# A change to a kernel

A Trainium2 kernel in raw Bass. Each change is traced through the code before it is run; then its result is given, and at the end why.

## The inputs

From the reference program:

~~~python
kernel_name = 'mk_adaln_d2_jaxref_r8_3477c4'
~~~

The reference program's inputs, by name, type and shape:

~~~text
L0_attn_x: float32 [8, 512, 128]
L0_attn_Wq: float32 [128, 128]
L0_attn_bq: float32 [128]
L0_attn_Wk: float32 [128, 128]
L0_attn_bk: float32 [128]
L0_attn_Wv: float32 [128, 128]
L0_attn_bv: float32 [128]
L0_attn_Wo: float32 [128, 128]
L0_attn_bo: float32 [128]
L0_attn_conv_w: float32 [8, 1, 3]
L0_attn_conv_b: float32 [8]
L0_ffn_g1: float32 [128]
L0_ffn_be1: float32 [128]
L0_ffn_mix_w: float32 [128, 128]
L0_ffn_mix_b: float32 [128]
L0_ffn_g2: float32 [128]
L0_ffn_be2: float32 [128]
L0_ffn_router_w: float32 [128, 8]
L0_ffn_w1: float32 [8, 128, 512]
L0_ffn_b1: float32 [8, 512]
L0_ffn_w2: float32 [8, 512, 128]
L0_ffn_b2: float32 [8, 128]
L0_c: float32 [8, 128]
L0_wmod: float32 [128, 768]
L1_attn_in_proj_w: float32 [512, 128]
L1_attn_conv_w: float32 [256, 1, 4]
L1_attn_conv_b: float32 [256]
L1_attn_x_proj_w: float32 [288, 256]
L1_attn_dt_proj_w: float32 [256, 256]
L1_attn_dt_proj_b: float32 [256]
L1_attn_A_log: float32 [256, 16]
L1_attn_D: float32 [256]
L1_attn_out_proj_w: float32 [128, 256]
L1_ffn_router_w: float32 [128, 8]
L1_ffn_router_b: float32 [8]
L1_ffn_w_c_fc: float32 [8, 128, 512]
L1_ffn_b_c_fc: float32 [8, 1, 512]
L1_ffn_w_gate: float32 [8, 128, 512]
L1_ffn_b_gate: float32 [8, 1, 512]
L1_ffn_w_c_proj: float32 [8, 512, 128]
L1_ffn_b_c_proj: float32 [8, 1, 128]
L1_c: float32 [8, 128]
L1_wmod: float32 [128, 768]
~~~

## The kernel

This version passes the check below. Parts that the changes do not touch are left out, as marked.

~~~python
from contextlib import ExitStack
import numpy as np
import concourse.bass as bass
from concourse import mybir
from concourse.alu_op_type import AluOpType as ALU
F32, BF16, F16, I32, U32 = mybir.dt.float32, mybir.dt.bfloat16, mybir.dt.float16, mybir.dt.int32, mybir.dt.uint32
ACT = mybir.ActivationFunctionType
AX = mybir.AxisListType
B, S, D = 8, 512, 128
P = 128
NT = S // P
HEADS, HD = 8, 16
TOPK = int(S * 0.2)
# ... lines 14 to 23 left out
LN_EPS = 1e-5
BIG = 1e30
Q_PART = (0, 0, 0, 1, 1, 1, 2, 2)
K_PART = (0, 1, 2, 0, 1, 2, 0, 1)
# ... lines 28 to 37 stand in the diff
MIDDLE = (WIN_LO + WIN_HI) / 2.0
FULL = (TOPK + 7) // 8
class Signal:
    def __init__(self, sem, per, unit, lag, fresh):
        self.sem, self.per, self.unit, self.lag = sem, per, unit, lag
        self.when, self.fresh = [], fresh
    def up(self, ins):
        ins.then_inc(self.sem, self.unit)
        self.fresh.append(self)
        return ins
    def at(self, b, i=0):
        assert b * self.per + i >= 0
        return self.sem, (b * self.per + i + 1) * self.unit
# ... lines 51 to 53 left out
    def all(self, b):
        return self.at(b, self.per - 1)
# ... lines 56 to 58 left out
    def up(self, ins):
        ins.then_inc(self.sem, 1)
        self.n += 1
        return self.n
    def settle(self):
        self.eng.wait_ge(self.sem, self.n)
# ... lines 65 to 67 left out
def emit(nc, ctx, A, out):
    sb = lambda name, shape, dt=F32: ctx.enter_context(nc.sbuf_tensor(name, shape, dt))
    ps = lambda name, shape, dt=F32: ctx.enter_context(nc.psum_tensor(name, shape, dt))
# ... lines 71 to 73 left out
    def sig(name, per=1, unit=1, lag=None):
        one = Signal(sem(name), per, unit, lag or (0.1 if unit == 1 else 2.8), fresh)
        signals[one.sem.name] = one
        return one
    od, oa = Own(dve, sem("dve")), Own(act, sem("act"))
    s_rare = sem("rare")
# ... lines 80 to 82 left out
    fold = sb("fold", [P, 32])
    zero_bf = sb("zero_bf", [P, S], BF16)
    iota_rev = sb("iota_rev", [P, NT, E])
    halfs = sb("halfs", [P, TILES])
    minus_big = sb("minus_big", [P, P], BF16)
    ones_col = sb("ones_col", [P, 1])
# ... lines 89 to 101 left out
    wts = {n: sb("w_" + n, shape) for n, shape in EARLY + LATER}
# ... lines 103 to 131 left out
    class Space:
        def __init__(self, name, norms):
            self.nrm = sb(name + "_nrm", [P, NT, D])
            self.stats = sb(name + "_stats", [P, NT, 6]); self.mv = sb(name + "_mv", [P, NT, 2])
            self.rstd = sb(name + "_rstd", [P, NT]); self.vpe = sb(name + "_vpe", [P, NT])
            self.hT = sb(name + "_hT", [P, S])
# ... lines 138 to 140 left out
            self.var, self.rooted = sig(name + "_var", norms), sig(name + "_rooted", norms)
            self.normal, self.turned = sig(name + "_normal", norms * NT), sig(name + "_turned", norms)
            self.normed = sig(name + "_normed", norms)
    att, rest = Space("att", 1), Space("rest", 5)
# ... lines 145 to 151 stand in the diff
    parts, parts2 = both_parts[:, 0], both_parts[:, 1]
    ctx_ = both_parts[:].rearrange("p a b t -> p (a b t)").bitcast(F32)[:, 0:2 * S].rearrange("p (a t) -> p a t", a=2)
    qk = sb("qk", [P, 2, HEADS, S], BF16)
    qs, ks = qk[:, 0], qk[:, 1]
    Vp = sb("Vp", [P, NT, HEADS, 32])
    Qpad = sb("Qpad", [P, NT, HEADS, 4, HD], BF16)
    gsum = sb("gsum", [P, S])
    wmask = sb("wmask", [P, TILES, S], BF16)
    zs = [z16[:].rearrange("p i t -> p (i t)").bitcast(F32)[:, n * S:(n + 1) * S] for n in range(6)]
# ... lines 161 to 170 stand in the diff
    mx, nmx, rsum, rrec = (sb(n, [P, NT, HEADS]) for n in ("mx", "nmx", "rsum", "rrec"))
    rexp = sb("rexp", [P, HEADS, 32]); och = sb("och", [P, 2, P])
    k_ps, q_ps, v_ps, kt, qt = sig("k_ps"), sig("q_ps"), sig("v_ps"), sig("kt"), sig("qt")
# ... lines 174 to 183 stand in the diff
    scored, emph, expd = sig("scored", TILES), sig("emph", TILES), sig("expd", TILES)
    pturned, carried, mixed = sig("pturned", TILES), sig("carried", TILES), sig("mixed", TILES)
    shared, shareT, chosen, divided = sig("shared", NT), sig("shareT", NT), sig("chosen", NT), sig("divided", NT)
    proj_ps, projected, outT, attended = sig("proj_ps"), sig("projected"), sig("outT"), sig("attended")
# ... lines 188 to 197 left out
    at_f = sb("at_f", [P, PICKS, E]); beyond = sb("beyond", [P, PICKS], I32)
# ... lines 199 to 211 left out
    rowsB = rest.hT[0:NS]
# ... lines 213 to 230 left out
    def sp_setup():
# ... lines 232 to 234 left out
        xin[0].up(sp.dma_start(xr[0][:], A["x"][0].rearrange("(j p) d -> p j d", p=P)))
# ... lines 236 to 244 left out
    def pool_setup():
        built.up(pool.memset(ident[:], 0.0)); pool.wait_ge(*built.at(0, 0))
        built.up(pool.affine_select(out=ident[:], in_=ident[:], compare_op=ALU.not_equal, fill=1.0, base=0,
                                    pattern=[[-1, P]], channel_multiplier=1))
# ... lines 249 to 251 left out
        built.up(pool.affine_select(out=ob, in_=ob, compare_op=ALU.is_ge, fill=0.0, base=0,
                                    pattern=[[-HD, HEADS], [0, HD]], channel_multiplier=1)); pool.wait_ge(*built.at(0, 4))
        built.up(pool.affine_select(out=ob, in_=ob, compare_op=ALU.is_ge, fill=0.0, base=HD - 1,
                                    pattern=[[HD, HEADS], [0, HD]], channel_multiplier=-1))
        built.up(pool.memset(zero_bf[:], 0.0))
        built.up(pool.memset(ones_col[:], 1.0))
        built.up(pool.memset(minus_big[:], 0.0)); pool.wait_ge(*built.at(0, 8))
        built.up(pool.affine_select(out=minus_big[:], in_=minus_big[:], compare_op=ALU.not_equal, fill=-BIG, base=0,
                                    pattern=[[-1, P]], channel_multiplier=1))
        built.up(pool.memset(fold[:], 0.0)); pool.wait_ge(*built.at(0, 10))
        ff = fold[:].rearrange("p (h d) -> p h d", d=HD)
# ... lines 263 to 269 left out
        built.up(pool.affine_select(out=upto[:], in_=upto[:], compare_op=ALU.is_ge, fill=0.0, base=0,
# ... lines 271 to 284 left out
    def pe_setup():
        pe.wait_ge(*loaded.all(0))
        pe.wait_ge(*siluc.at(0, 0))
        for l in range(2):
            for j in range(6):
                mm = pe.matmul(att.bank[l][:, j * B:(j + 1) * B], wmod[:, l, j * P:(j + 1) * P], wts["cT"][:, l, :], start=True, stop=True)
            modp.up(mm)
        bop.up(pe.matmul(att.bank[3][:, 0:1], wts["Wo"][:], wts["bv"][:], start=True, stop=True))
    def dve_setup():
        for n in range(8 * FULL):
            cleared.up(dve.memset(places[:, n:n + 1], float(n + 1)))
        for e in range(E):
            cleared.up(dve.memset(iota_rev[:, :, e:e + 1], float(E - e)))
            cleared.up(dve.memset(base[:, :, e:e + 1], float(CAP * e - 1)))
        for tz in (Vp, Qpad, pool_pad, xpad[0], xpad[1], rexp, cmid):
# ... lines 300 to 303 left out
        for l in range(2):
            dve.wait_ge(*modp.at(0, l))
            od.up(dve.tensor_copy(modT[l][:], att.bank[l][:, 0:6 * B].rearrange("p (j b) -> p b j", b=B))); od.settle()
# ... lines 307 to 309 left out
            od.up(dve.tensor_scalar(sgn[:], modT[l][:], 0.0, 2.0, ALU.is_ge, ALU.mult)); od.settle()
            od.up(dve.tensor_scalar(sgn[:], sgn[:], 1.0, None, ALU.subtract)); od.settle()
# ... lines 312 to 317 left out
        od.up(dve.tensor_tensor(bo2[:], att.bank[3][:, 0:1], wts["bo"][:], ALU.add)); od.settle()
# ... lines 319 to 321 left out
    def dve_late():
        gbs.up(dve.tensor_scalar(gbh[:], modT[1][:, :, 5], 0.5, None, ALU.mult))
        dve.wait_ge(*turnedP.at(0))
        gbs.up(dve.tensor_tensor(gbb[:], modT[1][:, :, 5:6].broadcast_to([P, B, E]),
                                 rest.bank[0][:, 0:E].rearrange("p (a e) -> p a e", a=1).broadcast_to([P, B, E]), ALU.mult))
# ... lines 327 to 331 left out
    def pe_norm(w, b, k):
        for j in range(NT):
            yield w.normal.at(b, k * NT + j)
            pe.wait_ge(*w.normal.at(b, k * NT + j))
            mm = pe.transpose(in_tiles(w.bank[0])[:, j, :], w.nrm[:, j, :], ident[:])
        w.turned.up(mm)
        yield 1.32
    def act_norm(w, b, k, scale, shift, dst):
        yield w.turned.at(b, k)
        act.wait_ge(*w.turned.at(b, k))
        w.normed.up(act.activation(dst[:], w.bank[0][:], ACT.Identity, bias=shift, scale=scale))
        yield 0.81
    def dve_norm(w, b, k, src):
        for j in range(NT):
            od.up(dve.bn_stats(w.stats[:, j, :], src[:, j, :]))
            yield 0.26
        od.settle()
        for j in range(NT):
            od.up(dve.bn_aggr(w.mv[:, j, :], w.stats[:, j, :]))
            yield 0.13
        od.settle()
        w.var.up(dve.tensor_scalar(w.vpe[:], w.mv[:, :, 1], LN_EPS, None, ALU.add))
        yield 0.21
        yield w.rooted.at(b, k)
        dve.wait_ge(*w.rooted.at(b, k))
        for j in range(NT):
            w.normal.up(dve.tensor_scalar(w.nrm[:, j, :], src[:, j, :], w.mv[:, j, 0:1], w.rstd[:, j:j + 1],
                                          ALU.subtract, ALU.mult))
            yield 0.36
    def pool_norm(w, b, k):
        yield w.var.at(b, k)
        pool.wait_ge(*w.var.at(b, k))
        w.rooted.up(pool.tensor_tensor(w.rstd[:], w.vpe[:], halfs[:, 0:NT], ALU.pow))
        yield 1.06
    def dve_split(src, dst, res, last):
        od.up(dve.tensor_copy(dst[:, 0, :], src)); od.settle()
        od.up(dve.tensor_tensor(res, src, dst[:, 0, :], ALU.subtract)); od.settle()
        od.up(dve.tensor_copy(dst[:, 1, :], res)); od.settle()
        last.up(dve.tensor_tensor(dst[:, 2, :], res, dst[:, 1, :], ALU.subtract))
# ... lines 371 to 382 left out
    def sp_stack(b):
# ... lines 384 to 402 left out
        yield below.all(b)
        sp.wait_ge(*below.all(b))
        yield from sp_stack_k()
    def pe_prepare(b):
        bk = att.bank
        yield from pe_norm(att, b, 0)
        yield att.normed.at(b)
        pe.wait_ge(*att.normed.at(b))
        k_ps.up(pe.matmul(bk[0][:], wts["Wk"][:], att.hT[:], start=True, stop=True))
        yield 1.09
        q_ps.up(pe.matmul(bk[1][:], wts["Wq"][:], att.hT[:], start=True, stop=True))
        yield 1.09
        for j in range(NT):
            mm = pe.matmul(bk[2][:, j * P:(j + 1) * P], att.hT[:, j * P:(j + 1) * P], wts["Wv"][:], start=True, stop=True)
        v_ps.up(mm)
        yield 1.32
        yield centred.at(b)
        pe.wait_ge(*centred.at(b))
        for j in range(NT):
            mm = pe.transpose(in_tiles(bk[0])[:, j, :], in_tiles(att.c[1])[:, j, :], ident[:])
# ... lines 423 to 426 left out
        for j in range(NT):
            mm = pe.matmul(bk[3][:, 0:P], att.nrm[:, j, :], att.nrm[:, j, :], start=j == 0, stop=j == NT - 1)
# ... lines 429 to 443 left out
        for j in range(NT):
            mm = pe.matmul(bk[3][:, 0:TILES].rearrange("p (h j) -> p h j", j=NT)[:, :, j], att.c[0][:, j * P:(j + 1) * P], heads,
# ... lines 446 to 450 left out
    def act_prepare(b):
        bk, mod = att.bank, modT[0][:, b]
        yield from act_norm(att, b, 0, mod[:, 1:2], mod[:, 0:1], att.hT)
        yield k_ps.at(b)
        act.wait_ge(*k_ps.at(b))
        kt.up(act.activation(KT[:], bk[0][:], ACT.Identity, bias=wts["bk"][:]))
# ... lines 457 to 459 left out
        qt.up(act.activation(QT[:], bk[1][:], ACT.Identity, bias=wts["bq"][:], scale=SCALE))
        yield 0.73
        yield kturned.at(b)
        act.wait_ge(*kturned.at(b))
# ... lines 464 to 479 stand in the diff
        yield 0.72
        od.up(dve.tensor_scalar(km[:], km[:], -1.0 / S, None, ALU.mult)); od.settle()
        yield 0.19
        centred.up(dve.tensor_scalar(c1[:], KT[:], km[:], None, ALU.add))
# ... lines 484 to 511 left out
        lens.up(dve.tensor_scalar(row_ms[:], bk[3][:, 0:TILES], (S * W_LO) ** 2 / S, 2.0 ** -40, ALU.mult, ALU.max))
# ... lines 513 to 516 left out
        qres = c0[:].rearrange("p (j h d) -> p j h d", j=NT, d=HD)
        for j in range(NT):
            od.up(dve.tensor_copy(Qpad[:, j, :, 0], qrow[:, j]))
            yield 0.26
        od.settle()
        for j in range(NT):
            qread.up(dve.tensor_tensor(qres[:, j], qrow[:, j], Qpad[:, j, :, 0], ALU.subtract))
            yield 0.26
        yield qread.all(b)
        dve.wait_ge(*qread.all(b))
        od.settle()
        for j in range(NT):
            od.up(dve.tensor_copy(Qpad[:, j, :, 1], qres[:, j]))
# ... lines 530 to 596 stand in the diff
            od.up(dve.tensor_scalar(over, c, WIN_HI + 0.5, None, ALU.is_gt))
            yield 0.26
            od.up(dve.tensor_scalar(under, c, WIN_LO - 0.5, None, ALU.is_lt))
            yield 0.22
            od.settle()
            if last:
# ... lines 603 to 611 stand in the diff
                yield 0.22
                od.up(dve.tensor_tensor(v["tn"], v["tn"], t, ALU.add)); od.settle()
# ... lines 614 to 626 stand in the diff
            od.up(dve.copy_predicated(t, over, v["tn"])); od.settle()
# ... lines 628 to 668 stand in the diff
        if g:
            yield folded.at(b, g - 1)
            act.wait_ge(*folded.at(b, g - 1))
        summed.up(act.activation(gsum[:], sums[:], ACT.Copy))
        yield 0.64
    def dve_rare(ins, n):
# ... lines 675 to 731 stand in the diff
                            n = dve_rare(dve.match_replace(general[:], best[u][:, 8 * r:8 * r + 8], general[:], -BIG), n)
# ... lines 733 to 743 stand in the diff
            if lo <= i - 1 < hi:
                yield masked.at(b, i - 1)
                pool.wait_ge(*masked.at(b, i - 1))
                weighed.up(pool.tensor_scalar(wmask[:, i - 1, :], wmask[:, i - 1, :], W_HI - W_LO, W_LO, ALU.mult, ALU.add))
                yield 0.67
    def dve_guess(b):
        for w, n, v in ((lo_tc, 0, -30.0), (lo_tc, 1, float(S)), (hi_tc, 0, 30.0), (hi_tc, 1, 0.0)):
            od.up(dve.memset(w[:, n, :], v))
        aim.up(dve.memset(tc[:, 0, :], GUESS))
        yield 0.3
    def pe_rescale(b):
        yield pooled.at(b)
        pe.wait_ge(*pooled.at(b))
        pool_ps.up(pe.matmul(att.bank[0][:], ones_block[:], att.c[0][:], start=True, stop=True))
        yield 1.09
    def act_rescale(b):
        yield pool_ps.at(b)
        act.wait_ge(*pool_ps.at(b))
        padded.up(act.activation(pool_pad[:, 1:S + 1], att.bank[0][:], ACT.Copy))
        yield 0.64
    def dve_rescale(b):
        c0, c1, c2 = att.c
        cw = wts["attn_cw"]
        for g in range(GROUPS):
            yield keyed.at(b, g)
            dve.wait_ge(*keyed.at(b, g))
# ... lines 770 to 782 left out
        od.up(dve.tensor_tensor(c1[:], KT[:], c2[:], ALU.mult)); od.settle()
# ... lines 784 to 786 left out
    lbank, tbank, obank = att.bank[0:2], att.bank[2], att.bank[3]
# ... lines 788 to 797 left out
    def pe_softmax(b):
        yield stacked.at(b, 13)
        pe.wait_ge(*stacked.at(b, 13))
        for i in range(TILES + 4):
            if i < TILES:
# ... lines 803 to 808 left out
            if 0 <= i - 3 < TILES:
# ... lines 810 to 821 left out
            if 0 <= i - 1 < TILES:
# ... lines 823 to 834 left out
    def act_softmax(b):
        for i in range(TILES + 4):
            if 0 <= i - 1 < TILES:
# ... lines 838 to 841 left out
                oa.up(act.activation(nmx[:, j, h:h + 1], mx[:, j, h:h + 1], ACT.Copy, scale=-1.0)); oa.settle()
# ... lines 843 to 846 left out
                expd.up(act.activation(prob[u], tsc[u], ACT.Exp, bias=nmx[:, j, h:h + 1], accum_out=rsum[:, j, h:h + 1]))
                yield 0.88
            if 0 <= i - 2 < TILES:
# ... lines 850 to 855 left out
                carried.up(act.activation(pT[n % 2], in_tiles(tbank), ACT.Copy))
                yield 0.53
    def dve_softmax(b):
        for i in range(TILES + 4):
            if i < TILES:
# ... lines 861 to 866 left out
                emph.up(dve.tensor_tensor_reduce(tsc[u], lbank[u][:], wmask[:, h * NT + j, :], 1.0 / W_LO, -BIG, ALU.mult,
                                                 ALU.max, mx[:, j, h:h + 1]))
                yield 0.74
            if i >= 3 and (i - 3) % HEADS == HEADS - 1:
# ... lines 871 to 876 left out
                od.up(dve.reciprocal(rrec[:, j], rsum[:, j])); od.settle()
                yield 0.23
                shared.up(dve.tensor_copy(rexp[:, :, 0:HD], rrec[:, j].rearrange("p (h a) -> p h a", a=1).broadcast_to([P, HEADS, HD])))
# ... lines 880 to 891 left out
    def pe_project(b):
        bk = att.bank
# ... lines 894 to 901 left out
        for j in range(NT):
            mm = pe.transpose(in_tiles(bk[1])[:, j, :], in_tiles(att.c[0])[:, j, :], ident[:])
        outT.up(mm)
        yield 1.32
    def act_project(b):
        yield proj_ps.at(b)
        act.wait_ge(*proj_ps.at(b))
        projected.up(act.activation(att.c[0][:], att.bank[0][:], ACT.Identity, bias=gbo[:, b:b + 1], scale=modT[0][:, b, 2:3]))
        yield 0.82
    def dve_project(b):
        yield outT.at(b)
        dve.wait_ge(*outT.at(b))
        attended.up(dve.tensor_tensor(xr[b % 3][:], xr[b % 3][:], in_tiles(att.bank[1]), ALU.add))
# ... lines 915 to 924 left out
    def dve_add(b, n):
        yield turned_back.at(b, 2 + n)
        dve.wait_ge(*turned_back.at(b, 2 + n))
        added.up(dve.tensor_tensor(xr[b % 3][:], xr[b % 3][:], in_tiles(rest.bank[1]), ALU.add))
        yield 0.72
    def dve_split_stacked(src, last):
        od.up(dve.tensor_copy(cpart[:], src)); od.settle()
        od.up(dve.tensor_tensor(cres[:], src, cpart[:], ALU.subtract)); od.settle()
        od.up(dve.tensor_copy(cmid[:], cres[:])); od.settle()
        od.up(dve.tensor_copy(cpart[32:64], cmid[32:64]))
        last.up(dve.tensor_tensor(cpart[64:96], cres[64:96], cmid[64:96], ALU.subtract))
# ... lines 936 to 939 left out
    def bcast(v):
        return v[:].rearrange("p (j a) -> p j a", a=1).broadcast_to([P, NT, E])
    def dve_first_max(src, oh, vmax, scratch):
        od.up(dve.tensor_reduce(vmax[:], src[:], AX.X, ALU.max)); od.settle()
        od.up(dve.tensor_tensor(scratch[:], src[:], bcast(vmax), ALU.is_equal)); od.settle()
        od.up(dve.tensor_tensor(scratch[:], scratch[:], iota_rev[:], ALU.mult)); od.settle()
        od.up(dve.tensor_reduce(sv["m"][:], scratch[:], AX.X, ALU.max)); od.settle()
        od.up(dve.tensor_tensor(oh[:], scratch[:], bcast(sv["m"]), ALU.is_equal)); od.settle()
    def pe_router(name):
        for j in range(NT):
            mm = pe.matmul(rest.bank[2][:, j * E:(j + 1) * E], rest.hT[:, j * P:(j + 1) * P], wts[name][:], start=True, stop=True)
# ... lines 951 to 998 left out
    def dve_mixture0(b):
        bk, (c0, c1, c2) = rest.bank, rest.c
        yield attended.at(b)
        dve.wait_ge(*attended.at(b))
# ... lines 1003 to 1202 left out
        softe.up(act.activation(e, e, ACT.Exp, scale=-1.0))
# ... lines 1204 to 1406 left out
        for n, bank in enumerate((bk[0], bk[1], bk[3])):
# ... lines 1408 to 1419 left out
        for n, bank in enumerate((bk[0], bk[1], bk[3])):
# ... lines 1421 to 1425 left out
    def dve_mixture1(b):
# ... lines 1427 to 1430 left out
        yield from dve_norm(rest, b, 4, xr[b % 3])
        yield lg_ps.at(b, 1)
        dve.wait_ge(*lg_ps.at(b, 1))
        od.up(dve.tensor_tensor(sm["lg"][:], logits, wts["router1_b"][:].rearrange("p (a e) -> p a e", a=1).broadcast_to([P, NT, E]), ALU.add)); od.settle()
# ... lines 1435 to 1443 left out
        expl.up(dve.tensor_tensor(sv["s"][:], sv["v2"][:], sv["v1"][:], ALU.subtract))
# ... lines 1445 to 1447 left out
        at = bk[1][:, 0:PICKS * E].rearrange("p (m e) -> p m e", e=E)
        od.up(dve.scalar_tensor_tensor(at_f[:], at, float(CAP), oh12[:], ALU.is_gt, ALU.mult)); od.settle()
        yield 0.25
        with nc.allow_low_precision(reason="whole numbers"):
            od.up(dve.tensor_reduce(beyond[:], at_f[:], AX.X, ALU.add)); od.settle()
            yield 0.27
        od.up(dve.scalar_tensor_tensor(at_f[:], at, float(CAP), base[:], ALU.min, ALU.add)); od.settle()
# ... lines 1455 to 1457 left out
        with nc.allow_low_precision(reason="whole numbers"):
            routed.up(dve.tensor_reduce(slot[:], at_f[:], AX.X, ALU.add))
# ... lines 1460 to 1464 left out
        routed.up(dve.copy_predicated(goes[:], beyond[:], spare[:]))
# ... lines 1466 to 1470 left out
        od.up(dve.reciprocal(sv["p1"][:], sv["s"][:])); od.settle()
# ... lines 1472 to 1474 left out
    def pool_mixture1(b):
        yield from pool_norm(rest, b, 4)
# ... lines 1477 to 1481 left out
        for m in range(PICKS):
            sent_in.up(pool.indirect_dma_start(slots, bass.IndirectOffsetOnAxis(ap=goes[:, m:m + 1], axis=0),
                                               rest.nrm[:, m % NT, :], None))
# ... lines 1485 to 1532 left out
    def act_experts1(b):
# ... lines 1534 to 1536 left out
        for n in range(STEPS1):
            if n < n_all:
# ... lines 1539 to 1543 left out
                kept1.up(act.activation(hid[n % 2], bk[n % 2][:, 0:CAP], ACT.Identity, bias=wts["bfcT"][:, n:n + 1]))
                yield 0.36
            if n >= 4 and (n - 4) % FC == 0 and (n - 4) // FC < E:
# ... lines 1547 to 1552 left out
                tanhs.up(act.activation(acts[e % 2], prods[e % 2], ACT.Tanh, scale=0.5))
                yield 0.62
            if n >= 8 and (n - 8) % FC == 0 and (n - 8) // FC < E:
# ... lines 1556 to 1558 left out
                resd.up(act.activation(resT[:, e * CAP:(e + 1) * CAP], bk[2 + e % 2][:, 0:CAP], ACT.Identity,
                                       bias=gbb[:, b, e:e + 1], scale=gbh[:, b:b + 1]))
                yield 0.38
        for n in range(3):
# ... lines 1563 to 1565 left out
            if n < 2:
                res_rows.up(act.activation(rowsS[:, 4 * n:4 * n + 4, :], in_tiles(bk[n]), ACT.Copy))
                yield 0.62
            else:
                oa.up(act.activation(rowsS[:, 8, :], bk[n][:, 0:P], ACT.Copy))
                yield 0.32
                res_rows.up(act.activation(rowsS[0:SLOTS - 9 * P, 9, :], bk[n][0:SLOTS - 9 * P, P:2 * P], ACT.Copy))
# ... lines 1573 to 1592 left out
    def dve_finish(b):
        yield fetched.all(b)
        dve.wait_ge(*fetched.all(b))
        x = xr[b % 3]
# ... lines 1597 to 1609 left out
    def sp_finish(b):
# ... lines 1611 to 1616 left out
        sent.up(sp.dma_start(out[b].rearrange("(j p) d -> p j d", p=P), xr[b % 3][:]))
        yield 0.45
    def sp_rows():
        for b in range(1, B):
# ... lines 1621 to 1623 left out
            xin[b % 3].up(sp.dma_start(xr[b % 3][:], A["x"][b].rearrange("(j p) d -> p j d", p=P)))
# ... lines 1625 to 1641 left out
    every = range(B)
    def pe_attention():
        for b in every:
            yield from pe_prepare(b)
            yield from pe_rescale(b)
            yield from pe_softmax(b)
            yield from pe_project(b)
# ... lines 1649 to 1656 stand in the diff
    def dve_attention():
# ... lines 1658 to 1668 stand in the diff
    def sp_attention():
        for b in every:
            yield from sp_stack(b)
    def pe_refills():
        for b in every:
            yield stacked.at(b, 10)
# ... lines 1675 to 1698 stand in the diff
                yield from pool_choice(b, g)
    def pe_rest():
        yield late.all(0)
        pe.wait_ge(*late.all(0))
# ... lines 1703 to 1706 left out
        for b in every:
# ... lines 1708 to 1713 left out
    def act_rest():
        yield late.all(0)
        act.wait_ge(*late.all(0))
        for b in every:
# ... lines 1718 to 1723 left out
    def dve_rest():
# ... lines 1725 to 1729 left out
        for b in every:
# ... lines 1731 to 1736 left out
    def pool_rest():
        pool_one_hots()
        yield 20.0
        for b in every:
            for k in range(3):
                yield from pool_norm(rest, b, k)
# ... lines 1743 to 1746 left out
    def dve_finishes():
        for b in every:
            yield from dve_finish(b)
    def pool_finishes():
        for b in every:
            yield from pool_finish(b)
    def sp_finishes():
        for b in every:
            yield from sp_finish(b)
    def sp_rest():
        for b in every:
            yield from sp_mamba(b)
            yield from sp_mixture1(b)
    def weave(chains, beside):
# ... lines 1761 to 1771 left out
        while heads:
            best = None
            for t, ready in heads.items():
# ... lines 1775 to 1781 left out
                if best is None or start < best[0] - NEAR or (start < best[0] + NEAR and behind < best[1]):
                    best = start, behind, t
            start, _, t = best
# ... lines 1785 to 1788 left out
            elif isinstance(said, float):
# ... lines 1790 to 1798 left out
    NEAR = 0.3
    sp_setup(); pool_setup(); act_setup(); pe_setup(); dve_setup()
    for eng in (pe, act, dve, pool, sp):
        started(eng)
# ... lines 1803 to 1809 stand in the diff
def kernel(**inputs):
    import concourse.bacc as bacc
    from concourse.bass_utils import run_bass_kernel_spmd
    a = {k: np.asarray(v) for k, v in inputs.items()}
    col = lambda v: np.ascontiguousarray(v.reshape(P, 1))
    chunks = lambda v, n: np.ascontiguousarray(v.reshape(n, P, *v.shape[1:]).swapaxes(0, 1))
# ... lines 1816 to 1842 left out
    data = {k: np.ascontiguousarray(v) for k, v in data.items()}
    nc = bacc.Bacc("TRN2", target_bir_lowering=False, num_devices=1)
    aps = {k: nc.dram_tensor("in_" + k, v.shape, mybir.dt.from_np(v.dtype), kind="ExternalInput").ap() for k, v in data.items()}
# ... lines 1846 to 1848 left out
    r = run_bass_kernel_spmd(nc, [{"in_" + k: v for k, v in data.items()}], core_ids=[0])
    return r.results[0]["out"]
~~~

## The check

Each version is built for the chip and then run in the instruction-level simulator with its race detector on. The run must end, and the outputs must be finite and agree with the reference within bounds. A version can fail by a data race, a semaphore race, a deadlock, NaN or inf, wrong values, a read of memory that it has not written, or a refusal by the build. The simulator fills memory that was never written with NaN and refuses most reads of bytes that still belong to an earlier tile.

## Change 1, to the kernel above

~~~diff
--- before.py
+++ after.py
@@ -28,10 +28,9 @@
 TILES = NT * HEADS
 GROUPS = 4
 GT = TILES // GROUPS
-HALVES = 2
-HT = TILES // HALVES
+ZT = TILES // 2
 GUESS = 0.87
-SIGNS = (4, 7, 7, 7, 0)
+SIGNS = (8, 14, 14, 14, 0)
 SLOPE = 1.0 / 143.0
 ROUNDS = len(SIGNS)
 WIN_LO, WIN_HI = TOPK - 8, TOPK - 1
@@ -145,7 +144,7 @@
     in_tiles = lambda t: t[:].rearrange("p (a b) -> p a b", b=P)
     xr = [sb(f"xr{i}", [P, NT, D]) for i in range(3)]
     xin, sent = [sig(f"xin{i}", 1, 16) for i in range(3)], sig("sent", 1, 16)
-    z16 = sb("z16", [P, HT, S], F16)
+    z16 = sb("z16", [P, ZT, S], F16)
     wmod = z16[:].rearrange("p i t -> p (i t)").bitcast(F32)[:, 0:12 * P].rearrange("p (l n) -> p l n", l=2)
     QT = sb("QT", [P, S]); KT = sb("KT", [P, S])
     both_parts = sb("both_parts", [P, 2, 3, S], BF16)
@@ -161,10 +160,17 @@
     prob, tsc, pT = zs[0:2], zs[2:4], [t.rearrange("p (a b) -> p a b", b=P) for t in zs[4:6]]
     best = [sb(f"best{u}", [P, 8 * FULL]) for u in range(2)]; pick = sb("pick", [P, 8 * FULL])
     general = att.c[0]
+    lent = [both_parts[:].rearrange("p a b t -> p (a b t)"), att.nrm[:].rearrange("p j d -> p (j d)"), att.hT[:], gsum[:],
+            att.c[1][:], att.c[0][:]]
+    z_at = [z16[:, i, :] for i in range(ZT)]
+    for t in lent:
+        t = t.bitcast(F16)
+        z_at += [t[:, n:n + S] for n in range(0, t.shape[1], S)]
+    assert len(z_at) == TILES
     tc, lo_tc, hi_tc, d_tc = (sb(n, [P, 2, TILES]) for n in ("tc", "lo_tc", "hi_tc", "d_tc"))
     g_ = {n: sb("g_" + n, [P, TILES]) for n in ("tn", "r", "rank", "v", "bad")}
     gi = {n: sb("gi_" + n, [P, 1, TILES], I32) for n in ("over", "under")}
-    flagf = sb("flagf", [1, HALVES, HT + 1]); flag = sb("flag", [1, HALVES, HT + 1], I32)
+    flagf = sb("flagf", [1, TILES + 1]); flag = sb("flag", [1, TILES + 1], I32)
     row_ms, row_scale = sb("row_ms", [P, TILES]), sb("row_scale", [P, TILES])
     km = sb("km", [P, 1]); gram = sb("gram", [P, P])
     pool_pad = sb("pool_pad", [P, S + 2])
@@ -174,10 +180,10 @@
     centred, kturned, krows, gram_ps, gramd = sig("centred"), sig("kturned"), sig("krows"), sig("gram_ps"), sig("gramd")
     qturned, gq_ps, qgq, len_ps, lens, roots = sig("qturned"), sig("gq_ps"), sig("qgq"), sig("len_ps"), sig("lens"), sig("roots")
     splitted, bounced, stacked = sig("splitted", 3), sig("bounced", 9, 16, 3.5), sig("stacked", 14, 16, 6.0)
-    qread = sig("qread", NT)
+    qread, qcut = sig("qread", NT), sig("qcut", NT)
     raw, zed = sig("raw", TILES), sig("zed", TILES)
-    aim, signed, counted = sig("aim", 1 + HALVES * (ROUNDS - 1)), sig("signed", HALVES * sum(SIGNS)), sig("counted", HALVES)
-    tallied, ranked = sig("tallied", HALVES), sig("ranked", HALVES)
+    aim, signed, counted = sig("aim", ROUNDS), sig("signed", sum(SIGNS)), sig("counted")
+    tallied, ranked = sig("tallied"), sig("ranked")
     below, masked, weighed, gathered = sig("below", TILES), sig("masked", TILES), sig("weighed", TILES), sig("gathered", TILES)
     summed, folded, keyed = sig("summed", GROUPS), sig("folded", GROUPS), sig("keyed", GROUPS)
     pooled, pool_ps, padded = sig("pooled"), sig("pool_ps"), sig("padded")
@@ -464,16 +470,19 @@
         krows.up(act.activation(att.nrm[:], in_tiles(bk[0]), ACT.Copy))
         yield 0.63
     def pool_prepare(b):
-        yield from pool_norm(att, b, 0)
         yield lens.at(b)
         pool.wait_ge(*lens.at(b))
         roots.up(pool.tensor_tensor(row_scale[:], row_ms[:], halfs[:], ALU.pow))
         yield 1.20
+    def dve_rows(b):
+        yield xin[b % 3].at(b // 3)
+        dve.wait_ge(*xin[b % 3].at(b // 3))
+        if b:
+            yield counted.at(b - 1)
+            dve.wait_ge(*counted.at(b - 1))
+        yield from dve_norm(att, b, 0, xr[b % 3])
     def dve_prepare(b):
         bk, (c0, c1, c2) = att.bank, att.c
-        yield xin[b % 3].at(b // 3)
-        dve.wait_ge(*xin[b % 3].at(b // 3))
-        yield from dve_norm(att, b, 0, xr[b % 3])
         yield kt.at(b)
         dve.wait_ge(*kt.at(b))
         od.up(dve.tensor_reduce(km[:], KT[:], AX.X, ALU.add)); od.settle()
@@ -530,67 +539,63 @@
             yield 0.20
         od.settle()
         for j in range(NT):
-            od.up(dve.tensor_tensor(Qpad[:, j, :, 2], qres[:, j], Qpad[:, j, :, 1], ALU.subtract))
+            qcut.up(dve.tensor_tensor(Qpad[:, j, :, 2], qres[:, j], Qpad[:, j, :, 1], ALU.subtract))
             yield 0.27
     def pe_raw(i, bank, stop):
         j, h = i % NT, i // NT
         return pe.matmul(bank[:], qs[:, h, j * P:(j + 1) * P], ks[:, h, :], start=True, stop=stop)
-    def pe_refill(b, g):
-        for i in range(g * HT, (g + 1) * HT):
-            if i:
-                yield zed.at(b, i - 1)
-                pe.wait_ge(*zed.at(b, i - 1))
-            raw.up(pe_raw(i, att.bank[0], True))
+    def pe_refill(b):
+        for i in range(TILES):
+            if i >= 3:
+                yield zed.at(b, i - 3)
+                pe.wait_ge(*zed.at(b, i - 3))
+            raw.up(pe_raw(i, att.bank[i % 3], True))
             yield 0.40
-    def act_refill(b, g):
+    def act_refill(b):
         yield roots.at(b)
         act.wait_ge(*roots.at(b))
-        if g:
-            yield ranked.at(b, g - 1)
-            act.wait_ge(*ranked.at(b, g - 1))
-        for i in range(g * HT, (g + 1) * HT):
+        for i in range(TILES):
+            if i == TILES - 2:
+                yield qcut.all(b)
+                act.wait_ge(*qcut.all(b))
             yield raw.at(b, i)
             act.wait_ge(*raw.at(b, i))
-            zed.up(act.activation(z16[:, i % HT, :], att.bank[0][:], ACT.Copy, scale=row_scale[:, i:i + 1]))
+            zed.up(act.activation(z_at[i], att.bank[i % 3][:], ACT.Copy, scale=row_scale[:, i:i + 1]))
             yield 0.63
-    def aimed(b, g, k):
-        return aim.at(b, 0 if k == 0 else 1 + g * (ROUNDS - 1) + k - 1)
-    def act_search(b, g):
+    def act_search(b):
         for k in range(ROUNDS):
             for n in range(SIGNS[k]):
-                i = (g + 1) * HT - 1 - n
+                i = TILES - 1 - n
                 if n == 0:
-                    yield aimed(b, g, k)
-                    act.wait_ge(*aimed(b, g, k))
+                    yield aim.at(b, k)
+                    act.wait_ge(*aim.at(b, k))
                 if k == 0:
                     yield zed.at(b, i)
                     act.wait_ge(*zed.at(b, i))
-                signed.up(act.activation(wmask[:, i, :], z16[:, i % HT, :], ACT.Sign, scale=-1.0, bias=tc[:, 0, i:i + 1],
+                signed.up(act.activation(wmask[:, i, :], z_at[i], ACT.Sign, scale=-1.0, bias=tc[:, 0, i:i + 1],
                                          accum_out=tc[:, 1, i:i + 1]))
                 yield 0.73
-    def dve_search(b, g):
-        sl = slice(g * HT, (g + 1) * HT)
-        v = {n: w[:, sl] for n, w in g_.items()}
-        t, c, tl, cl = tc[:, 0, sl], tc[:, 1, sl], lo_tc[:, 0, sl], lo_tc[:, 1, sl]
-        over, under = gi["over"][:, 0, sl], gi["under"][:, 0, sl]
-        over2, under2 = (gi[n][:, :, sl].broadcast_to([P, 2, HT]) for n in ("over", "under"))
+    def dve_search(b):
+        v = {n: w[:] for n, w in g_.items()}
+        t, c, tl, cl = tc[:, 0], tc[:, 1], lo_tc[:, 0], lo_tc[:, 1]
+        over, under = gi["over"][:, 0], gi["under"][:, 0]
+        over2, under2 = (gi[n][:].broadcast_to([P, 2, TILES]) for n in ("over", "under"))
         for k in range(ROUNDS):
             last = k == ROUNDS - 1
             od.settle()
-            yield aimed(b, g, k)
-            dve.wait_ge(*aimed(b, g, k))
-            for n in range(HT - SIGNS[k]):
-                i = g * HT + n
+            yield aim.at(b, k)
+            dve.wait_ge(*aim.at(b, k))
+            for i in range(TILES - SIGNS[k]):
                 if k == 0:
                     yield zed.at(b, i)
                     dve.wait_ge(*zed.at(b, i))
-                od.up(dve.tensor_scalar(wmask[:, i, :], z16[:, i % HT, :], tc[:, 0, i:i + 1], None, ALU.is_ge, ALU.add,
+                od.up(dve.tensor_scalar(wmask[:, i, :], z_at[i], tc[:, 0, i:i + 1], None, ALU.is_ge, ALU.add,
                                         accum_out=tc[:, 1, i:i + 1]))
                 yield 0.67
             if SIGNS[k]:
-                by_act = tc[:, 1, (g + 1) * HT - SIGNS[k]:(g + 1) * HT]
-                yield signed.at(b, g * sum(SIGNS) + sum(SIGNS[:k + 1]) - 1)
-                dve.wait_ge(*signed.at(b, g * sum(SIGNS) + sum(SIGNS[:k + 1]) - 1))
+                by_act = tc[:, 1, TILES - SIGNS[k]:]
+                yield signed.at(b, sum(SIGNS[:k + 1]) - 1)
+                dve.wait_ge(*signed.at(b, sum(SIGNS[:k + 1]) - 1))
                 od.up(dve.tensor_scalar(by_act, by_act, -0.5, S / 2.0, ALU.mult, ALU.add))
                 yield 0.26
             od.settle()
@@ -603,9 +608,9 @@
                 counted.up(dve.tensor_tensor(v["bad"], over, under, ALU.max))
                 yield 0.21
                 continue
-            od.up(dve.copy_predicated(lo_tc[:, :, sl], over2, tc[:, :, sl]))
+            od.up(dve.copy_predicated(lo_tc[:], over2, tc[:]))
             yield 0.25
-            od.up(dve.copy_predicated(hi_tc[:, :, sl], under2, tc[:, :, sl]))
+            od.up(dve.copy_predicated(hi_tc[:], under2, tc[:]))
             yield 0.25
             if k < 2:
                 od.up(dve.tensor_scalar(v["tn"], c, -MIDDLE, SLOPE, ALU.add, ALU.mult)); od.settle()
@@ -614,13 +619,13 @@
                 yield 0.22
             else:
                 od.settle()
-                od.up(dve.tensor_tensor(d_tc[:, :, sl], lo_tc[:, :, sl], hi_tc[:, :, sl], ALU.subtract)); od.settle()
+                od.up(dve.tensor_tensor(d_tc[:], lo_tc[:], hi_tc[:], ALU.subtract)); od.settle()
                 yield 0.24
-                od.up(dve.reciprocal(v["r"], d_tc[:, 1, sl])); od.settle()
+                od.up(dve.reciprocal(v["r"], d_tc[:, 1])); od.settle()
                 yield 0.24
                 od.up(dve.scalar_tensor_tensor(v["r"], cl, -MIDDLE, v["r"], ALU.add, ALU.mult)); od.settle()
                 yield 0.22
-                od.up(dve.tensor_tensor(v["r"], v["r"], d_tc[:, 0, sl], ALU.mult)); od.settle()
+                od.up(dve.tensor_tensor(v["r"], v["r"], d_tc[:, 0], ALU.mult)); od.settle()
                 yield 0.22
                 od.up(dve.tensor_tensor(v["tn"], tl, v["r"], ALU.subtract)); od.settle()
                 yield 0.22
@@ -628,41 +633,42 @@
             yield 0.24
             aim.up(dve.copy_predicated(t, under, v["tn"]))
             yield 0.24
-    xbank, sums = att.bank[1:3], att.bank[3]
-    def pe_choice(b, g):
-        lo, hi = g * GT, (g + 1) * GT
-        half = lo // HT
-        if g:
-            yield keyed.at(b, g - 1)
-            pe.wait_ge(*keyed.at(b, g - 1))
-        if lo % HT == 0:
-            yield counted.at(b, half)
-            pe.wait_ge(*counted.at(b, half))
-            tallied.up(pe.matmul(sums[0:1, 0:HT], ones_col[:], g_["bad"][:, lo:lo + HT], start=True, stop=True))
-            yield 0.12
-        yield ranked.at(b, half)
-        pe.wait_ge(*ranked.at(b, half))
-        for i in range(lo, hi + 2):
-            if i < hi:
-                if i >= 2:
-                    yield masked.at(b, i - 2)
-                    pe.wait_ge(*masked.at(b, i - 2))
-                pe_raw(i, xbank[i % 2], False)
+    xbank, sums = att.bank[0:3], att.bank[3]
+    def pe_choice(b):
+        yield counted.at(b)
+        pe.wait_ge(*counted.at(b))
+        tallied.up(pe.matmul(sums[0:1, 0:TILES], ones_col[:], g_["bad"][:], start=True, stop=True))
+        yield 0.12
+        yield ranked.at(b)
+        pe.wait_ge(*ranked.at(b))
+        m = 0
+        for i in range(TILES + 3):
+            if i < TILES:
+                if i >= 3:
+                    yield masked.at(b, i - 3)
+                    pe.wait_ge(*masked.at(b, i - 3))
+                pe_raw(i, xbank[i % 3], False)
                 yield 0.40
-                below.up(pe.matmul(xbank[i % 2][:], minus_big[:], wmask[:, i, :], start=False, stop=True))
+                below.up(pe.matmul(xbank[i % 3][:], minus_big[:], wmask[:, i, :], start=False, stop=True))
                 yield 0.33
-            if i - 2 >= lo:
-                j, h = (i - 2) % NT, (i - 2) // NT
+            if i > GT and i % GT == 2:
+                g = i // GT - 1
+                yield summed.at(b, g)
+                pe.wait_ge(*summed.at(b, g))
+                folded.up(pe.matmul(sums[32 * g:32 * (g + 1), :], fold[:], gsum[:], start=True, stop=True))
+                yield 1.09
+            while m < min(i - 1, TILES) and (m == 0 or m % GT or i >= m + 3):
+                j, h = m % NT, m // NT
                 o = 64 * (h % 2)
-                yield weighed.at(b, i - 2)
-                pe.wait_ge(*weighed.at(b, i - 2))
-                gathered.up(pe.matmul(sums[o:o + 64, :], Qpad[:, j, h].rearrange("p a d -> p (a d)"), wmask[:, i - 2, :],
+                if m and m % GT == 0:
+                    yield keyed.at(b, m // GT - 1)
+                    pe.wait_ge(*keyed.at(b, m // GT - 1))
+                yield weighed.at(b, m)
+                pe.wait_ge(*weighed.at(b, m))
+                gathered.up(pe.matmul(sums[o:o + 64, :], Qpad[:, j, h].rearrange("p a d -> p (a d)"), wmask[:, m, :],
                                       start=j == 0, stop=j == NT - 1))
                 yield 0.45
-        yield summed.at(b, g)
-        pe.wait_ge(*summed.at(b, g))
-        folded.up(pe.matmul(sums[32 * g:32 * (g + 1), :], fold[:], gsum[:], start=True, stop=True))
-        yield 1.09
+                m += 1
     def act_choice(b, g):
         yield gathered.at(b, (g + 1) * GT - 1)
         act.wait_ge(*gathered.at(b, (g + 1) * GT - 1))
@@ -675,57 +681,53 @@
         ins.then_inc(s_rare, 1)
         dve.wait_ge(s_rare, n)
         return n + 1
-    def dve_ranks(b, half):
-        lo, hi = half * HT, (half + 1) * HT
-        sl, fl, few = slice(lo, hi), flagf[:, half], flag[:, half]
-        yield tallied.at(b, half)
-        dve.wait_ge(*tallied.at(b, half))
-        od.up(dve.tensor_copy(fl[:, 0:HT], sums[0:1, 0:HT])); od.settle()
+    def dve_ranks(b):
+        over = gi["over"][:, 0]
+        yield tallied.at(b)
+        dve.wait_ge(*tallied.at(b))
+        od.up(dve.tensor_copy(flagf[:, 0:TILES], sums[0:1, 0:TILES])); od.settle()
         yield 0.19
-        od.up(dve.tensor_reduce(fl[:, HT:HT + 1], fl[:, 0:HT], AX.X, ALU.add)); od.settle()
+        od.up(dve.tensor_reduce(flagf[:, TILES:TILES + 1], flagf[:, 0:TILES], AX.X, ALU.add)); od.settle()
         yield 0.19
-        od.up(dve.tensor_copy(few, fl)); od.settle()
+        od.up(dve.tensor_copy(flag[:], flagf[:])); od.settle()
         yield 0.70
-        rare = dve.value_load(few[0:1, HT:HT + 1], min_val=0, max_val=P * HT)
+        rare = dve.value_load(flag[0:1, TILES:TILES + 1], min_val=0, max_val=P * TILES)
         with dve.If(rare > 0):
-            n = dve_rare(dve.copy_predicated(tc[:, 0, sl], gi["over"][:, 0, sl], hi_tc[:, 0, sl]), 1)
-            n = dve_rare(dve.copy_predicated(tc[:, 1, sl], gi["over"][:, 0, sl], hi_tc[:, 1, sl]), n)
-            for i in range(lo, hi):
-                n = dve_rare(dve.tensor_scalar(wmask[:, i, :], z16[:, i % HT, :], tc[:, 0, i:i + 1], None, ALU.is_ge), n)
+            n = dve_rare(dve.copy_predicated(tc[:, 0], over, hi_tc[:, 0]), 1)
+            n = dve_rare(dve.copy_predicated(tc[:, 1], over, hi_tc[:, 1]), n)
+            for i in range(TILES):
+                n = dve_rare(dve.tensor_scalar(wmask[:, i, :], z_at[i], tc[:, 0, i:i + 1], None, ALU.is_ge), n)
             dve.sem_clear(s_rare)
-        ranked.up(dve.tensor_scalar(g_["rank"][:, sl], tc[:, 1, sl], -1.0, float(TOPK), ALU.mult, ALU.add))
+        ranked.up(dve.tensor_scalar(g_["rank"][:], tc[:, 1], -1.0, float(TOPK), ALU.mult, ALU.add))
         yield 0.30
-    def dve_choice(b, g):
-        lo, hi = g * GT, (g + 1) * GT
-        half = lo // HT
-        if lo % HT == 0:
-            yield from dve_ranks(b, half)
+    def dve_choice(b):
+        yield from dve_ranks(b)
         picked = {}
-        for i in range(lo, hi + 2):
-            if lo <= i - 1 < hi:
+        for i in range(TILES + 3):
+            if 0 <= i - 1 < TILES:
                 dve.wait_ge(od.sem, picked[i - 1])
-                masked.up(dve.scalar_tensor_tensor(wmask[:, i - 1, :], xbank[(i - 1) % 2][:], g_["v"][:, i - 1:i], wmask[:, i - 1, :],
+                masked.up(dve.scalar_tensor_tensor(wmask[:, i - 1, :], xbank[(i - 1) % 3][:], g_["v"][:, i - 1:i], wmask[:, i - 1, :],
                                                    ALU.is_ge, ALU.add))
                 yield 0.78
-            if i < hi:
+            if i < TILES:
                 u = i % 2
                 yield below.at(b, i)
                 dve.wait_ge(*below.at(b, i))
                 if i - 2 in picked:
                     dve.wait_ge(od.sem, picked[i - 2])
-                od.up(dve.max(best[u][:, 0:8], xbank[u][:]))
+                od.up(dve.max(best[u][:, 0:8], xbank[i % 3][:]))
                 yield 0.62
-                bad = dve.value_load(flag[0:1, half, i % HT:i % HT + 1], min_val=0, max_val=P)
-                if i == lo:
-                    yield ranked.at(b, half)
-                    dve.wait_ge(*ranked.at(b, half))
+                bad = dve.value_load(flag[0:1, i:i + 1], min_val=0, max_val=P)
+                if i == 0:
+                    yield ranked.at(b)
+                    dve.wait_ge(*ranked.at(b))
                 od.settle()
                 picked[i] = od.up(dve.scalar_tensor_tensor(pick[:, 8 * u:8 * u + 8], places[:, 0:8], g_["rank"][:, i:i + 1], best[u][:, 0:8],
                                                            ALU.is_equal, ALU.mult, accum_out=g_["v"][:, i:i + 1]))
                 yield 0.32
                 with dve.If(bad > 0):
                     od.settle()
-                    n = dve_rare(dve.tensor_copy(general[:], xbank[u][:]), 1)
+                    n = dve_rare(dve.tensor_copy(general[:], xbank[i % 3][:]), 1)
                     for r in range(FULL):
                         n = dve_rare(dve.max(best[u][:, 8 * r:8 * r + 8], general[:]), n)
                         if r < FULL - 1:
@@ -733,11 +735,13 @@
                     n = dve_rare(dve.scalar_tensor_tensor(pick[:], places[:], g_["rank"][:, i:i + 1], best[u][:], ALU.is_equal, ALU.mult,
                                                           accum_out=g_["v"][:, i:i + 1]), n)
                     dve.sem_clear(s_rare)
-        ch = slice(32 * g, 32 * (g + 1))
-        yield folded.at(b, g)
-        dve.wait_ge(*folded.at(b, g))
-        keyed.up(dve.tensor_tensor(att.c[2][ch, :], KT[ch, :], sums[ch, :], ALU.mult))
-        yield 0.72
+            if i > GT and i % GT == 2:
+                g = i // GT - 1
+                ch = slice(32 * g, 32 * (g + 1))
+                yield folded.at(b, g)
+                dve.wait_ge(*folded.at(b, g))
+                keyed.up(dve.tensor_tensor(att.c[2][ch, :], KT[ch, :], sums[ch, :], ALU.mult))
+                yield 0.72
     def pool_choice(b, g):
         lo, hi = g * GT, (g + 1) * GT
         for i in range(lo, hi + 2):
@@ -1649,8 +1653,7 @@
     def act_attention():
         for b in every:
             yield from act_prepare(b)
-            for g in range(HALVES):
-                yield from act_search(b, g)
+            yield from act_search(b)
             yield from act_rescale(b)
             yield from act_softmax(b)
             yield from act_project(b)
@@ -1658,11 +1661,16 @@
         for b in every:
             yield from dve_prepare(b)
             yield from dve_guess(b)
-            for g in range(HALVES):
-                yield from dve_search(b, g)
+            yield from dve_search(b)
             yield from dve_rescale(b)
             yield from dve_softmax(b)
             yield from dve_project(b)
+    def dve_norms():
+        for b in every:
+            yield from dve_rows(b)
+    def pool_norms():
+        for b in every:
+            yield from pool_norm(att, b, 0)
     def pool_attention():
         for b in every:
             yield from pool_prepare(b)
@@ -1675,24 +1683,20 @@
             pe.wait_ge(*stacked.at(b, 10))
             yield qread.all(b)
             pe.wait_ge(*qread.all(b))
-            for g in range(HALVES):
-                yield from pe_refill(b, g)
+            yield from pe_refill(b)
     def act_refills():
         for b in every:
-            for g in range(HALVES):
-                yield from act_refill(b, g)
+            yield from act_refill(b)
     def pe_choices():
         for b in every:
-            for g in range(GROUPS):
-                yield from pe_choice(b, g)
+            yield from pe_choice(b)
     def act_choices():
         for b in every:
             for g in range(GROUPS):
                 yield from act_choice(b, g)
     def dve_choices():
         for b in every:
-            for g in range(GROUPS):
-                yield from dve_choice(b, g)
+            yield from dve_choice(b)
     def pool_choices():
         for b in every:
             for g in range(GROUPS):
@@ -1803,7 +1807,7 @@
     weave(((537.0, 0.0, (("pe", pe_rest()), ("act", act_rest()), ("dve", dve_rest()), ("pool", pool_rest()), ("sp", sp_rest()),
                     ("dve", dve_finishes()), ("pool", pool_finishes()), ("sp", sp_finishes()))),
            (481.0, 1.3, (("pe", pe_choices()), ("act", act_choices()), ("dve", dve_choices()), ("pool", pool_choices()),
-                         ("pe", pe_attention()), ("act", act_attention()), ("dve", dve_attention()), ("pool", pool_attention()),
+                         ("pe", pe_attention()), ("act", act_attention()), ("dve", dve_attention()), ("pool", pool_attention()), ("dve", dve_norms()), ("pool", pool_norms()),
                          ("sp", sp_attention()), ("pe", pe_refills()), ("act", act_refills())))),
           (("sp", sp_rows()), ("sp", sp_ups()), ("sp", sp_downs())))
     sp.wait_ge(*sent.at(B - 1))
~~~

### Trace

**1. Hunks in order.**
- Constants: `ZT=16`; `SIGNS=(8,14,14,14,0)`, sum 50.
- `z16` becomes `[P,ZT,S]`, the same 16 tiles.
- `lent`/`z_at`: z tiles 16 to 31 in borrowed buffers. `flagf`/`flag` become `[1,33]`.
- Signals: new `qcut`; `aim`, `signed`, `counted`, `tallied`, `ranked` lose their halves.
- The att norm moves to the chains `dve_norms` and `pool_norms`, via `dve_rows`.
- `pe_refill`/`act_refill` use banks 0 to 2 in turn.
- `act_search`/`dve_search` cover 32 tiles.
- `pe_choice`/`dve_choice` become one loop, with `xbank=att.bank[0:3]` and `sums=bank[3]`.
- `dve_ranks` covers 32 tiles. The drivers follow.

**2. Size of `z_at`.** `z16` gives 16. `both_parts` has 2·3·512 = 3072 two-byte elements, giving 6 (16–21). The five fp32 buffers have 512 floats each, or 1024 F16, so two tiles each: nrm 22–23, hT 24–25, gsum 26–27, c1 28–29, c0 30–31. The total is 32 and the assert holds. Starts are multiples of 1024 bytes, so the alignment rule of the Trainium skill's SBUF page holds. New SBUF is negligible.

**3. Does a refill overwrite live data?** PE starts after `stacked.at(b, 10)` and `qread.all(b)`.
- Tiles 16–21: the split parts have gone out through the bounce before the eleven stack loads finish. The exact DMAs are left out; `stacked.at(b,10)` is the printed gate.
- 22–23: `krows` and the gram matmuls precede `lens`, and `act_refill` waits on `roots`, which waits on `lens`.
- 24–25: the K, Q and V matmuls reading hT precede raw(24) on PE, and matmuls complete in program order.
- 26–27: gsum of b-1 was read by `folded`, which DVE awaited before `keyed`.
- 28–29: c1 is centred K, read before `qread` in the DVE order.
- 30–31: `qres` is a view of c0 and is still read by the last Qpad subtraction after `qread`. At i=30, `act.wait_ge(*qcut.all(b))` closes this; ACT writes neither tile earlier.

**4. Refill banks.** Raw 0, 1, 2 go to banks 0, 1, 2; raw 3 waits zed(0); raw 31 (bank 1) waits zed(28). `zed` reads `bank[i % 3]`, matching. Are banks 1 and 2 free at the first pass? Bank 1 held Q, read for `QT`, on which the stack depends. Bank 2 held V; its evacuation is not printed. PE waits for `qread.all(b)`, near the end of `dve_prepare`, so an evacuation in the omitted DVE lines before it would be covered. Nothing printed shows a later reader.

**5. Search indices.** `aim` has per 5: the guess gives index 0 and rounds 0–3 give 1–4. Round 4 emits `counted` and continues. `signed` waits at 7, 21, 35, 49, with per 50; `SIGNS[4]=0` skips the wait. In round 0 ACT takes 31 down to 24 and DVE 0..23. In round 1 ACT takes 31..18 and DVE 0..17. In round 4 DVE writes all 32 masks; it has already waited on `signed` for ACT's sign writes. In round 0 DVE sees zed(0..23) and reaches 24..31 through `signed`, since each ACT sign waits its zed. `by_act` covers the right last columns.

**6. Choice loop, PE against DVE.** i=0,1,2 need no mask. i=3 waits masked(0), which frees bank 0; DVE emits that at its i=1. Gathers: i=2 does m=0; i=9 does m=7. At i=10 PE issues below(10), then waits summed(0), which needs gathered(7), already issued; then it folds. m=8 fails `i >= m + 3`, so bank 3 keeps the folded rows. DVE at i=10 emits masked(9), reads below(10), waits folded(0) and emits keyed(0). PE at i=11 waits masked(8), issues below(11), waits keyed(0), gathers 8 and 9. No cycle.

**7. Middle and end.** Folds fall at i=18 and i=26. At i=33 m reaches 31; i=34 is the last of `range(35)` and folds g=3. DVE has the same range: masked(31) at i=32, keyed(3) at i=34. Counts: gathered 32, folded 4, keyed 4, matching the signals.

**8. Bank 3 ownership.** Tally writes `sums[0:1,0:32]`, DVE copies it before `ranked`, and the first gather comes after `ranked`. ACT reads all of `sums` after gathered(8g+7); the fold waits `summed`; the next gather waits `keyed`. gsum is rewritten only after `folded.at(b,g-1)`. The fold writes one quadrant with start, and nothing is half accumulated there. Readers and PE writes never overlap.

**9. The x banks.** `dve.max`, the rare copy and `masked` all read `xbank[i%3]`, and PE reuses it only after `masked`. `best[u]` still has two slots with the wait on `picked[i-2]`. `general` is c0, tiles 30–31, overwritten only after `dve_ranks` has rebuilt the masks.

**10. Early norm.** `dve_rows(b)` writes nrm, tiles 22–23 of b-1, after `counted(b-1)`. ACT's last reads of them are covered by `signed`, DVE's search reads by the wait on `counted(b-1)`. Could the rare rebuild in `dve_ranks(b-1)` come afterwards and read norms? It also follows `counted`, after a tally. The nrm write needs stats, aggregation, `var`, and Pool's `rooted` first: 1.04+0.52+0.21+1.06 µs against roughly 1.3 µs for the ranks. The weave normally puts ranks first, but no wait enforces it, and it matters only if flagged rows exist. hT is written by `act_norm` in the attention chain, after the softmax. Does anything write nrm between `counted(b-1)` and the transposes of b? The printed softmax and projection lines do not write nrm; the rest is left out.

**11. Norm scratch.** The vpe rewrite follows the `rooted` wait. The rstd rewrite waits `var`, which DVE issues after the previous normals. xr of row b is awaited on `xin`. Chains are emitted only once a signal is available, judging by the yields, so a wait should not precede its producer.

**12. Removed waits.** The old `ranked(g-1)` in `act_refill` guarded slot reuse between halves; no slot now repeats within a row. For the next row, stacked(b+1) and roots(b+1) follow DVE's softmax, hence the ranks. The rare block reads `z_at` before `ranked`, and `sem_clear` remains in place.

**13. Weighing.** No certain fault appears. The riskiest new access is the loan of c0 to tiles 30–31, closed by `act.wait_ge(*qcut.all(b))`. Next is the early nrm write, guarded by `counted.at(b - 1)` with a small unguarded rare path. The likely outcome is a pass.

Verdict before the run: it passes the check (chance of passing: 77 in 100).

### Result

The version failed with a data race.

~~~text
PsumBankConflict: PSUM bank conflict (core 0): PE WRITE(ps_att1) and the earlier DVE READ(ps_att1) both use PSUM bank 1, partitions 0-31, and nothing orders them: the earlier instruction is DVE instruction #565 and engine PE is only synchronized with DVE instructions through #564.
Prior Instruction I-4629 : DVE TensorTensor wait:S[s_outT]>=1 out=[dt.float32@xr0_set:[[512, 128], [1, 512]]] in=[dt.float32@xr0_set:[[512, 128], [1, 512]], dt.float32@ps_att1_set:[[512, 128], [1, 512]]] op=AluOpType.add  update:S[s_attended]++1
Current Instruction I-4648 :  PE Matmult out=[dt.float32@ps_att1_set:[[512, 128], [1, 512]]] in=[dt.float32@att_hT_set:[[512, 128], [1, 512]], dt.float32@w_Wq_set:[[128, 128], [1, 128]]] start_tensor_calc=True stop_tensor_calc=True tile_size=(128, 128) tile_position=(0, 0)  update:S[s_q_ps]++1
~~~

## Trying a fix

PE's Q matmul (I-4648, `s_q_ps`) writes `ps_att1` while DVE #565 (I-4629), the residual add of `dve_project`, reads it; PE is synchronized with DVE only through #564. The add is row 0's, so the matmul is row 1's. Before the change, `dve_norm(b)` followed `dve_project(b - 1)` in `dve_attention`, so `normal(b)` implied `attended(b - 1)`. Moving it to `dve_norms` lets `normal`, then `normed`, arrive without the add. A repair must order bank 1's rewrite after `attended(b - 1)`; a wait before the Q matmul does so and keeps the early norm, which a wait in `dve_rows` would delay. The same move leaves the `nrm` write free to precede the rare rebuild, which reads tiles 22 and 23; `ranked(b - 1)` must gate it.

~~~diff
--- before.py
+++ after.py
@@ -417,4 +417,7 @@
         k_ps.up(pe.matmul(bk[0][:], wts["Wk"][:], att.hT[:], start=True, stop=True))
         yield 1.09
+        if b:
+            yield attended.at(b - 1)
+            pe.wait_ge(*attended.at(b - 1))
         q_ps.up(pe.matmul(bk[1][:], wts["Wq"][:], att.hT[:], start=True, stop=True))
         yield 1.09
@@ -479,6 +482,6 @@
         dve.wait_ge(*xin[b % 3].at(b // 3))
         if b:
-            yield counted.at(b - 1)
-            dve.wait_ge(*counted.at(b - 1))
+            yield ranked.at(b - 1)
+            dve.wait_ge(*ranked.at(b - 1))
         yield from dve_norm(att, b, 0, xr[b % 3])
     def dve_prepare(b):
~~~

The add raises `attended` itself, so PE cannot write bank 1 before that read ends. The add needs only `outT`, issued earlier by PE, so no cycle forms. `ranked(b - 1)` follows every search and rare read of the lent `nrm` tiles and depends on no later norm. Bank 0 is covered by `projected`, banks 2 and 3 likely by softmax waits in left-out lines. A second lost ordering at a row boundary is the remaining risk, moderate because row 1 was barely reached. Chance of passing: 80 in 100.

The patched version passed the check.

The run confirms the wait before the Q matmul; it was not run on a chip. That wait cures the fault. The `ranked` hunk was not tested alone, and whether the check ever takes the rare block is not shown. That hunk holds the early norm back until `dve_ranks` is done. The forecast's coverage of banks 2 and 3 rests on a guess at left-out lines, and PE's wait on `projected`, which would cover bank 0, is not printed either. The check reported no further fault.

## Why change 1 failed

The deciding rule is in the Trainium skill's PSUM page: TensorE writing a bank and quadrant while VectorE reads it raises `PSUM_COLLISION`, with wrong read data likely. What protected these lines before was DVE's program order, carried to PE by the norm signals. PE's earlier transposes into the bank order DVE after PE, not PE after DVE. With no wait, a chip can overlap the two; actual overlap was not run on one.

The trace in hindsight. Step 12 went wrong. It listed only the removed `ranked` wait and missed the DVE order lost when the norm left `dve_prepare`. Step 10 met the moved norm but asked only about `nrm`, `hT` and the norm's timing against the ranks. Step 4 asked whether bank 1 was free, but only for the refill, without going back to the earlier Wq write. Step 13 carried the miss on when it found no certain fault. Walking row 1's PE waits back to DVE would have shown the gap.

The counts hold: folds at 10, 18, 26 and 34, and 50 signs. Step 10's second concern, rare tiles read from `nrm` after an early norm, was real in the code: both sides run on DVE, so only the woven issue order decided it. The patched version orders them through `ranked`; no run shows a failure there.

To carry over. When work moves out of a sequential chain into its own chain, list every PSUM bank and every SBUF buffer that another engine reuses after waiting on that work's signals, and check that some wait still orders the reuse after the last earlier use.
